# A change to a kernel

A Trainium2 kernel in raw Bass. Each change is traced through the code before it is run; then its result is given, and at the end why.

## The inputs

From the reference program:

~~~python
kernel_name = 'mk_gnn_resnorm_d4_gnn_r8_a627c1'
~~~

The reference program's inputs, by name, type and shape:

~~~text
x: float32 [6250, 48]
src: int32 [206250]
dst: int32 [206250]
edge_attr_40: float32 [206250, 40]
edge_type_8: int32 [206250]
edge_weight: float32 [206250]
edge_weight1: float32 [206250, 1]
node_type_119: int32 [6250]
node_vec: float32 [6250]
L0_gnn_weight1: float32 [8, 48, 48]
L0_gnn_weight2: float32 [8, 48, 48]
L0_gnn_bias1: float32 [48]
L0_gnn_bias2: float32 [48]
L3_gnn_W1: float32 [48, 40]
L3_gnn_b1: float32 [48]
L3_gnn_W2: float32 [48, 48]
L3_gnn_b2: float32 [48]
L3_gnn_emb: float32 [119, 32]
L3_gnn_adaptW: float32 [32, 32]
L3_gnn_gamma: float32 [48]
L3_gnn_beta: float32 [48]
~~~

## The kernel

This version passes the check below. Parts that the changes do not touch are left out, as marked.

~~~python
from contextlib import ExitStack
import numpy as np
import concourse.bass as bass
from concourse import mybir
F32 = mybir.dt.float32
BF16 = mybir.dt.bfloat16
I32 = mybir.dt.int32
U16 = mybir.dt.uint16
ALU = mybir.AluOpType
ACT = mybir.ActivationFunctionType
AX_X = mybir.AxisListType.X
PE_ONLY = (mybir.EngineType.PE,)
DVE_ONLY = (mybir.EngineType.DVE,)
ACT_ONLY = (mybir.EngineType.Activation,)
P = 128
N_NODES, FEAT, N_EDGES = 6250, 48, 206250
RELS, ATTR, EMB = 8, 40, 32
N_BUCKETS = -(-N_NODES // P)
SLOTS = N_BUCKETS + 1
# ... lines 20 to 22 left out
TILES_IN = -(-N_EDGES // P)
GROUP = 8
GROUPS = -(-(TILES_IN + N_BUCKETS) // GROUP)
TILES = GROUPS * GROUP
QUAD = 4
QUADS_IN = TILES_IN // QUAD
QUADS = TILES // QUAD
assert QUADS_IN * QUAD == TILES_IN
BANK = 512
ACC_W = 50
PER_BANK = BANK // ACC_W
ACC_BANKS = SLOTS // PER_BANK
assert ACC_BANKS * PER_BANK == SLOTS
REC = 52
R_CW, R_LO, R_DST = FEAT, FEAT + 1, FEAT + 2
META = 4
M_LO, M_IDX, M_SRC, M_NORM = range(META)
X3_MJ, X3_EMB = FEAT, FEAT + 1
X3_W = FEAT + 1 + EMB
RING = 4
RECS = 8
SPAN = 2
CHUNK = 2
CHUNKS = SLOTS // CHUNK
PAIRS = RELS // 2
CUTOFF, LN_EPS = 6.0, 1e-5
# ... lines 49 to 55 stand in the diff
            return ctx.enter_context(nc.sbuf_tensor(name, shape, dt))
        def sem(name):
            return ctx.enter_context(nc.semaphore(name))
        def dram(name, shape, dt=F32):
            return nc.dram_tensor(name, shape, dt, kind="Internal").ap()
# ... lines 61 to 63 left out
        x3_table = dram("x3_table", (NODES, X3_W))
        emb_table = dram("emb_table", (P, 2 * EMB))
        by_dst = dram("by_dst", (TILES * P, META))
        by_src = dram("by_src", (TILES * P, REC))
        ident = sb("ident", [P, P])
        before = sb("before", [P, P])
        upto = sb("upto", [P, P])
        iota = sb("iota", [P, SPAN * P])
        iota_b = sb("iota_b", [P, SPAN * P], BF16)
        ones = sb("ones", [P, P])
        zeros_b = sb("zeros_b", [P, BANK], BF16)
        default = sb("default", [P, GROUP * REC])
# ... lines 76 to 80 left out
        b2r = sb("b2r", [P, FEAT])
        embT = sb("embT", [EMB, P])
        adaptT = sb("adaptT", [EMB, EMB])
        emb_rows = sb("emb_rows", [P, 2 * EMB])
        rw1 = sb("rw1", [FEAT, PAIRS, 2 * FEAT])
# ... lines 86 to 91 stand in the diff
        zeros_c = sb("zeros_c", [P, 1])
        halfpi = sb("halfpi", [P, 1])
        big = sb("big", [P, 4 * TILES_IN])
        src_i = big[:, 0:TILES_IN].bitcast(I32)
        dst_i = sb("dst_i", [P, TILES_IN], I32)
        until_sorted = sb("until_sorted", [P, 2 * TILES_IN])
        cw = until_sorted[:, 0:TILES_IN]
        lo_src = until_sorted[:, TILES_IN:2 * TILES_IN]
        embs = until_sorted[:, 0:SLOTS * 2 * EMB].rearrange("p (b w) -> p b w", w=2 * EMB)
        row_dst = sb("row_dst", [P, TILES_IN], I32)
        row_src = sb("row_src", [P, TILES_IN], I32)
        bucket = sb("bucket", [P, TILES_IN], BF16)
        hit = big[:, TILES_IN:2 * TILES_IN].bitcast(U16).rearrange("p (s t) -> p s t", s=2)
        count = big[:, 2 * TILES_IN:3 * TILES_IN]
        scratch = big[:, 3 * TILES_IN:4 * TILES_IN]
        assert 4 * TILES_IN >= SLOTS * P
# ... lines 108 to 110 left out
        meta_b = sb("meta_b", [P, TILES, META])
        small = sb("small", [P, 8, SLOTS])
        small_i = sb("small_i", [P, SLOTS], I32)
        at_table = sb("at_table", [P, TILES], I32)
        flag = sb("flag", [P, 1], I32)
        X = sb("X", [P, SLOTS, FEAT])
        V = sb("V", [P, SLOTS, FEAT])
# ... lines 118 to 121 left out
        dinv = sb("dinv", [P, SLOTS])
        seg_max = sb("seg_max", [P, SLOTS])
        ring = sb("ring", [P, RING, GROUP, X3_W])
        ex = sb("ex", [P, 2, QUAD, SPAN * P])
# ... lines 126 to 129 left out
        W = sb("W", [P, 2, QUAD, SPAN * P])
        W_g = W[:, :, :, :].rearrange("p s j (h n) -> p s (j h) n", n=P)
        hot = row_dst[:, 0:QUAD * SPAN * P].bitcast(BF16).rearrange("p (s j n) -> p s j n", s=2, j=QUAD)
        hot_lo = sb("hot_lo", [P, 2, QUAD, P], BF16)
# ... lines 134 to 139 left out
        bt = free[:, TILES:2 * TILES]
        tens = free[:, 2 * TILES:3 * TILES]
        bt_i = free[:, 3 * TILES:4 * TILES].bitcast(I32)
        red = sb("red", [P, 2, QUAD, SPAN])
        hi_hot = sb("hi_hot", [P, 2, QUAD, SLOTS], BF16)
        ps = ctx.enter_context(nc.psum_tensor("ps", [P, 8 * BANK], F32))
        def bank(i, n=BANK, parts=P, at=0):
            return ps[0:parts, i * BANK + at:i * BANK + at + n]
# ... lines 148 to 164 left out
        s_dve = sem("s_dve")
        s_cosarg = sem("s_cosarg")
        s_cos = sem("s_cos")
# ... lines 168 to 181 left out
        s_gat = [sem(f"s_gat{i}") for i in range(RING)]
        s_w = sem("s_w")
        s_used = sem("s_used")
# ... lines 185 to 195 left out
        s_degh = sem("s_degh")
        s_deg = sem("s_deg")
        s_mask = sem("s_mask")
        s_mval = sem("s_mval")
        s_mT = sem("s_mT")
        s_red = sem("s_red")
        s_maxd = sem("s_maxd")
        s_diag = sem("s_diag")
        s_bc = sem("s_bc")
        s_bcc = sem("s_bcc")
# ... lines 206 to 212 stand in the diff
        s_ei = sem("s_ei")
        s_eir = sem("s_eir")
        s_out = sem("s_out")
        block = ctx.enter_context(nc.Block())
# ... lines 217 to 232 stand in the diff
        wgt_2 = big[:, 2320:2320 + 2 * GROUP].rearrange("p (s j) -> p s j", s=2)
# ... lines 234 to 240 stand in the diff
        def _(sp):
            def const(dst, src):
                sp.dma_start(dst, src).then_inc(s_const, 16)
                n_const[0] += 16
            sp.dma_start(dst_i[:, :], A["dst"]).then_inc(s_edges, 16)
            sp.dma_start(count_i, A["etype"]).then_inc(s_edges, 16)
            sp.dma_start(src_i, A["src"]).then_inc(s_edges, 16)
            sp.dma_start(scratch, A["norm"]).then_inc(s_edges, 16)
            sp.dma_start(cw, A["dist"]).then_inc(s_edges, 16)
            const(ident[:, :], A["const"][0])
            const(before[:, :], A["const"][1])
            const(upto[:, :], A["const"][2])
            for h in range(SPAN):
                const(iota[:, h * P:(h + 1) * P], A["const"][3 + h])
            const(first[:, :], A["const"][3 + SPAN])
# ... lines 256 to 272 left out
            sp.wait_ge(s_set, 1)
# ... lines 274 to 276 left out
            sp.dma_start(node_z[:, :], A["node_z"]).then_inc(s_node, 16)
            sp.dma_start(node_mj[:, :], A["node_mj"]).then_inc(s_node, 16)
            for c in range(CHUNKS):
                if c >= 2:
                    sp.wait_ge(s_h1p, c - 1)
                sp.dma_start(xT[:, c % 2, :], A["xT"][:, c * CHUNK * P:(c + 1) * CHUNK * P]) \
                    .then_inc(s_xT[c % 2], 16)
                if c >= 1:
                    for n in range((c - 1) * CHUNK, c * CHUNK):
                        sp.wait_ge(s_h2, n + 1)
                        sp.dma_start(h2_table[n * P * RELS:(n + 1) * P * RELS, :].rearrange("(p r) w -> p (r w)", r=RELS),
                                     h2[:, n % 2, :]).then_inc(s_h2w[n % 2], 16)
            for n in range((CHUNKS - 1) * CHUNK, SLOTS):
                sp.wait_ge(s_h2, n + 1)
                sp.dma_start(h2_table[n * P * RELS:(n + 1) * P * RELS, :].rearrange("(p r) w -> p (r w)", r=RELS),
                             h2[:, n % 2, :]).then_inc(s_h2w[n % 2], 16)
            sp.wait_ge(s_embs, 1)
            sp.dma_start(emb_table, emb_rows[:, :]).then_inc(s_embw, 16)
            dv = by_src.rearrange("(g p j) w -> p g (j w)", p=P, j=GROUP)
            sp.dma_start(dv, default[:, None, :].to_broadcast([P, GROUPS, GROUP * REC])).then_inc(s_init, 16)
            sp.wait_ge(s_plan[1], 1)
            sp.dma_start(X[:, :, :], A["x"]).then_inc(s_node, 16)
            for c in range(-(-QUADS_IN // 2)):
                n = min(2, QUADS_IN - 2 * c)
                if c >= 2:
                    sp.wait_ge(s_sp, 2 * (c - 1))
                sp.dma_start(attr[:, c % 2, 0:n * QUAD * P], A["attrT"][:, 2 * c * QUAD * P:(2 * c + n) * QUAD * P]) \
                    .then_inc(s_attr[c % 2], 16)
            sp.wait_ge(s_tab, 1)
            sp.dma_start(table_v(x1_table), X[:, :, :]).then_inc(s_tabw, 16)
            for i in range(RECS):
                sp.wait_ge(s_sc[i], 16 * QUAD * len(range(i, QUADS_IN, RECS)))
            for j in range(GROUP):
                sp.dma_start(meta_a[:, :, :].rearrange("p (g j) w -> p g j w", j=GROUP)[:, :, j, :],
                             by_src_v[:, :, j, FEAT:REC]).then_inc(s_m2, 16)
            for i in range(2):
                sp.wait_ge(s_tab, 2 + i)
                sp.dma_start(table_v(y_table[i]), V[:, :, :]).then_inc(s_tabw, 16)
            sp.wait_ge(s_tab, 4)
# ... lines 316 to 324 stand in the diff
            sp.dma_start(A["out"][full * P:N_NODES, :], X[0:N_NODES - full * P, full, :]).then_inc(s_out, 16)
            sp.wait_ge(s_out, 32)
        @block.gpsimd
        def _(pool):
            meta_b_i = meta_b[:, :, :].bitcast(I32)
            meta_a_i = meta_a[:, :, :].bitcast(I32)
            pool.wait_ge(s_flag, 1)
            halves = (slice(0, GROUPS // 2), slice(GROUPS // 2, GROUPS))
            with pool.If(pool.value_load(flag[0:1, 0:1], min_val=0, max_val=1)):
                for h in halves:
                    pool.dma_start(by_dst_v[:, h, :], default_meta[:, None, :].to_broadcast([P, GROUPS // 2, GROUP * META])) \
# ... lines 336 to 338 left out
                for t in range(TILES_IN):
                    pool.indirect_dma_start(by_dst, bass.IndirectOffsetOnAxis(ap=row_dst[:, t:t + 1], axis=0),
                                            meta_b[:, t, :], None).then_inc(s_s1, 16)
# ... lines 342 to 347 left out
            def gather(k, table, width, index):
                for g in range(GROUPS):
                    gg = k * GROUPS + g
                    if gg >= RING:
                        pool.wait_ge(s_used, 2 * (gg - RING + 1))
                    for j in range(GROUP):
                        pool.indirect_dma_start(ring[:, gg % RING, j, 0:width], None, table,
                                                bass.IndirectOffsetOnAxis(ap=index(g * GROUP + j), axis=0)) \
                            .then_inc(s_gat[gg % RING], 16)
            for i in range(2):
                pool.wait_ge(s_h2w[i], 16 * SLOTS // 2)
# ... lines 359 to 361 left out
            for q in range(QUADS_IN):
                pool.wait_ge(s_rec, q + 1)
                for j in range(QUAD):
                    t = q * QUAD + j
                    pool.indirect_dma_start(by_src, bass.IndirectOffsetOnAxis(ap=row_src[:, t:t + 1], axis=0),
# ... lines 367 to 369 left out
            pool.wait_ge(s_small, QUADS_IN)
            pool.wait_ge(s_degh, QUADS_IN)
            for b in range(SLOTS):
                pool.indirect_dma_start(embs[:, b, :], None, emb_table,
                                        bass.IndirectOffsetOnAxis(ap=node_z[:, b:b + 1], axis=0)).then_inc(s_embg, 16)
# ... lines 375 to 377 left out
            by_s = lambda t: meta_a_i[:, t, R_DST - FEAT:R_DST - FEAT + 1]
            pool.wait_ge(s_tabw, 32)
            gather(2, y_table[0], FEAT, by_s)
            pool.wait_ge(s_tabw, 48)
            gather(3, y_table[1], FEAT, by_s)
# ... lines 383 to 389 stand in the diff
        @block.tensor
        def _(pe):
            pe.wait_ge(s_const, n_const[0])
            pe.wait_ge(s_set, 4)
            pe.matmul(bank(7, EMB), embT[:, :], adaptT[:, :], start=True, stop=True).then_inc(s_embp, 1)
            pe.transpose(bank(7, EMB, at=64), embT[:, :], ident[0:EMB, 0:EMB]).then_inc(s_embp, 1)
            pe.wait_ge(s_b0in, 1)
            for i in range(4):
                mm = pe.matmul(bank(i, ICH), first[:, :], count[:, i * ICH:(i + 1) * ICH], start=True, stop=True)
            mm.then_inc(s_b0, 1)
            def relation_chunk(c):
# ... lines 401 to 403 left out
                for q in range(PAIRS):
                    mm = pe.matmul(bank(5 + q // 2, CHUNK * P, 2 * FEAT, (q % 2) * CHUNK * P), rw1[:, q, :],
                                   xT[:, c % 2, :], start=True, stop=True)
                mm.then_inc(s_h1p, 1)
                pe.wait_ge(s_h1, 2 * (c + 1))
                for i in range(CHUNK):
# ... lines 410 to 414 left out
                    for q in range(PAIRS):
                        mm = pe.matmul(bank(7 if n % 2 else 4, 2 * FEAT, P, q * 2 * FEAT), h1[:, q, i * P:(i + 1) * P],
                                       rw2[:, q, :], start=True, stop=True)
                    mm.then_inc(s_h2p, 1)
# ... lines 419 to 421 left out
            pe.matmul(bank(3, 1), ones[:, :], small[:, 6, 0:1], start=True, stop=True).then_inc(s_flagp, 1)
            def plan_sums(o):
                pe.wait_ge(s_tot[o], 1)
                tot = small[:, 0, 0:N_BUCKETS]
                pe.matmul(bank(5, N_BUCKETS), before[:, :], tot, start=True, stop=True)
                pe.matmul(bank(5, N_BUCKETS, at=64), ones[:, :], tot, start=True, stop=True)
                pe.matmul(bank(5, 1, N_BUCKETS, at=128), tot, ones[:, 0:1], start=True, stop=True).then_inc(s_pre[o], 1)
                pe.wait_ge(s_nt[o], 1)
                pe.matmul(bank(5, 1, N_BUCKETS, at=130), upto[0:N_BUCKETS, 0:N_BUCKETS], small[0:N_BUCKETS, 4, 0:1],
                          start=True, stop=True).then_inc(s_end[o], 1)
                for i in range(4):
                    pe.wait_ge(s_cmp[o], i + 1)
                    pe.matmul(bank(6, TCH), ones[0:N_BUCKETS, :], started[:, i * TCH:(i + 1) * TCH],
                              start=True, stop=True).then_inc(s_bt[o], 1)
            pe.wait_ge(s_flag, 1)
            with pe.If(pe.value_load(flag[0:1, 0:1], min_val=0, max_val=1)):
                plan_sums(0)
            pe.wait_ge(s_order, 1)
            def zero_acc():
# ... lines 441 to 452 stand in the diff
                        for h, regs in enumerate((here, after)):
                            mm = pe.matmul(ps[:, bass.ds(regs[t], width)], W[:, i, j, h * P:(h + 1) * P],
# ... lines 455 to 473 stand in the diff
            zero_acc()
            for g in range(GROUPS):
# ... lines 476 to 483 stand in the diff
                    c = q // 2
                    if q % 2 == 0:
                        pe.wait_ge(s_attr[c % 2], 16 * (c // 2 + 1))
                    if q >= 2:
                        pe.wait_ge(s_s, q - 1)
                    pe.matmul(bank(5 + q % 2, QUAD * P, FEAT), w1T[:, :],
# ... lines 490 to 492 left out
                if 0 <= r < QUADS_IN:
                    pe.wait_ge(s_s, r + 1)
                    if r >= 2:
                        pe.wait_ge(s_rec, r - 1)
                    for j in range(QUAD):
# ... lines 498 to 518 stand in the diff
                sum_quads(1, g, FEAT + 1)
            for k in (2, 3):
# ... lines 521 to 549 stand in the diff
            act.wait_ge(s_set, 4)
            for c in range(CHUNKS):
                act.wait_ge(s_h1p, c + 1)
                if c >= 1:
                    act.wait_ge(s_h2p, CHUNK * c)
                for i in range(2):
# ... lines 556 to 563 stand in the diff
                ap = ap[:, :, :] if name == "exp" else ap
# ... lines 565 to 571 stand in the diff
                    act.wait_ge(s_sp, q + 1)
                    if q >= 2:
                        act.wait_ge(s_gp, q - 1)
                    act.activation(sT[:, q % 2, :], bank(5 + q % 2, QUAD * P, FEAT), ACT.Silu,
                                   bias=b1c[:, 0:1]).then_inc(s_s, 1)
                    if q >= RECS:
                        act.wait_ge(s_sc[q % RECS], 16 * QUAD * (q // RECS))
                    ts = slice(q * QUAD, (q + 1) * QUAD)
# ... lines 580 to 608 stand in the diff
            serve()
            serve()
            for g in range(GROUPS):
                for i in range(2):
                    act.wait_ge(s_ohp, 2 * g + i + 1)
                    act.activation(oh_T[:, g % 2, 4 * i:4 * i + 4, :],
                                   bank(5 + i).rearrange("p (j n) -> p j n", j=4), ACT.Copy).then_inc(s_ohT, 1)
            serve()
            serve()
        @block.vector
        def _(dve):
            chain = [0]
            def link(ins):
                chain[0] += 1
                ins.then_inc(s_dve, 1)
                dve.wait_ge(s_dve, chain[0])
# ... lines 625 to 630 left out
            dve.tensor_copy(iota_b[:, :], iota[:, :]).then_inc(s_set, 1)
# ... lines 632 to 634 left out
            dve.tensor_copy(emb_rows[:, EMB:2 * EMB], bank(7, EMB)).then_inc(s_embs, 1)
# ... lines 636 to 646 left out
            for i in range(4):
                ts = slice(i * ICH, (i + 1) * ICH)
                dve.tensor_copy(bt[:, ts], bank(i, ICH))
                last = dve.scalar_tensor_tensor(meta_b[:, ts, M_LO], bank(i, ICH), -float(P), dst_i[:, ts],
                                                ALU.mult, ALU.add)
            link(last)
            link(dve.memset(bt[:, TILES_IN:TILES], float(N_BUCKETS - 1)))
            def columns(row, after, link):
                link(dve.tensor_scalar(bt_i, bt, float(after), 205.0, ALU.add, ALU.mult))
                link(dve.tensor_scalar(bt_i, bt_i, 11, None, ALU.logical_shift_right))
                link(dve.tensor_copy(tens, bt_i))
                link(dve.tensor_scalar(tens, tens, float(BANK - PER_BANK * ACC_W), float(after * ACC_W),
                                       ALU.mult, ALU.add))
                r = slice(row, row + 1)
                link(dve.scalar_tensor_tensor(at_table[r, :], bt[r, :], float(ACC_W), tens[r, :], ALU.mult, ALU.add))
# ... lines 662 to 669 stand in the diff
            link(dve.tensor_scalar(small[:, 6, 1:2], small[:, 6, 1:2], 0.0, None, ALU.is_lt))
            dve.tensor_tensor(small[:, 6, 0:1], small[:, 6, 0:1], small[:, 6, 1:2], ALU.add).then_inc(s_flagin, 1)
            for n in range(SLOTS):
                if n == 1:
                    dst_columns(link)
# ... lines 675 to 677 left out
                dve.tensor_copy(h2[:, n % 2, :], bank(7 if n % 2 else 4, RELS * FEAT)).then_inc(s_h2, 1)
            dve.wait_ge(s_flagp, 1)
            dve.tensor_scalar(flag[:, :], bank(3, 1), 0.5, None, ALU.is_gt).then_inc(s_flag, 1)
            def split(key, lo_out, link):
                link(dve.tensor_scalar(scratch_i, key, P.bit_length() - 1, None, ALU.logical_shift_right))
                yield
                link(dve.tensor_copy(bucket[:, :], scratch_i))
# ... lines 685 to 689 left out
            def totals(o, link):
# ... lines 691 to 694 left out
                dve.tensor_copy(small[:, 1, 0:N_BUCKETS], small[:, 0, 0:N_BUCKETS]).then_inc(s_tot[o], 1)
            def tables(o, link):
# ... lines 697 to 710 left out
                dve.tensor_copy(small[0:N_BUCKETS, 4, 0:1], one).then_inc(s_nt[o], 1)
# ... lines 712 to 723 left out
            def ranks(o, rows, link):
# ... lines 725 to 742 left out
                dve.tensor_tensor(rows, scratch_i, count_i, ALU.bitwise_or).then_inc(s_plan[o], 1)
                dve.wait_ge(s_plan[o], 1)
            def cutoff(link):
# ... lines 746 to 763 left out
                dve.tensor_tensor(cw, cw, count, ALU.min).then_inc(s_cosarg, 1)
                yield
                dve.wait_ge(s_cos, 1)
# ... lines 767 to 785 left out
            def asked():
                ask[0] += 1
                dve.wait_ge(s_sr, ask[0])
            def bc(ap):
                return ap[:, :, None].to_broadcast([P, SLOTS, FEAT])
            def layernorm(out, last=None):
# ... lines 792 to 798 left out
                dve.tensor_scalar(mean, mean, 1.0 / FEAT, LN_EPS, ALU.mult, ALU.add).then_inc(s_sq, 1)
# ... lines 800 to 806 left out
            def weights(k):
                for g in range(GROUPS):
                    gg = k * GROUPS + g
                    dve.wait_ge(s_used, 2 * (gg - 1))
                    for j in range(GROUP):
                        last = dve.tensor_scalar(W_g[:, gg % 2, j, :], iota[:, 0:P],
                                                 meta_a[:, g * GROUP + j, R_LO - FEAT:R_LO - FEAT + 1], None,
                                                 ALU.is_equal)
                    last.then_inc(s_w, 2)
            dve.wait_ge(s_order, 1)
            dve.tensor_copy(red[:, 0, 0:1, 0], zeros_c[:, 0:1]).then_inc(s_epi, 1)
            early = [split(src_i, lo_src, link), cutoff(link), totals(1, link)]
            late = [ranks(1, row_src[:, :], link)]
            def steps(queue, n):
                while queue and n > 0:
                    try:
                        next(queue[0])
# ... lines 824 to 829 stand in the diff
                    if q >= 2:
                        dve.wait_ge(s_used, q - 1)
                    for j in range(QUAD):
                        t = q * QUAD + j
# ... lines 834 to 839 stand in the diff
                    steps(early, 1000)
# ... lines 841 to 857 stand in the diff
                last = dve.tensor_tensor(banks(V)[:, k], acc[:, k, :, 0:FEAT],
                                         rb2[:, None, :].to_broadcast([P, PER_BANK, FEAT]), ALU.add)
            last.then_inc(s_epi, 1)
            dve.wait_ge(s_epi, 2)
            link(dve.scalar_tensor_tensor(V[:, :, :], V[:, :, :], 0.0, X[:, :, :], ALU.max, ALU.add))
# ... lines 863 to 883 stand in the diff
                    dve.wait_ge(s_small, r + 1)
# ... lines 885 to 907 stand in the diff
                for j in range(QUAD):
                    last = dve.tensor_scalar(hot[:, q % 2, j, :], iota_b[:, :],
                                             meta_b[:, q * QUAD + j, M_LO:M_LO + 1], None, ALU.is_equal)
                link(last)
                dve.wait_ge(s_ex, q + 1)
                dve.scalar_tensor_tensor(W[:, q % 2, :, :], ex[:, q % 2, :, :], 1.0, hot[:, q % 2, :, :],
                                         ALU.min, ALU.mult).then_inc(s_w, 1)
            dve.wait_ge(s_used, 4 * GROUPS)
            link(dve.tensor_scalar(small[:, 5, :].rearrange("p (k s) -> p k s", k=ACC_BANKS), acc[:, :, :, FEAT],
                                   1e-30, None, ALU.max))
            link(dve.reciprocal(small[:, 5, :], small[:, 5, :]))
            for k in range(ACC_BANKS):
                inv = small[:, 5, k * PER_BANK:(k + 1) * PER_BANK]
                last = dve.tensor_tensor(banks(V)[:, k], acc[:, k, :, 0:FEAT],
                                         inv[:, :, None].to_broadcast([P, PER_BANK, FEAT]), ALU.mult)
            last.then_inc(s_epi, 1)
            dve.wait_ge(s_epi, 3)
            dve.tensor_scalar(Q[:, :, :], V[:, :, :], 0.0, None, ALU.min).then_inc(s_sq, 1)
# ... lines 926 to 930 left out
            dve.tensor_tensor(V[:, :, :], X[:, :, :], bc(dinv[:, :]), ALU.mult).then_inc(s_tab, 1)
            dve.wait_ge(s_m2, 16 * GROUP)
            for k in (2, 3):
                weights(k)
                dve.wait_ge(s_used, 2 * (k + 1) * GROUPS)
                dve.wait_ge(s_tabw, 16 * k)
                dve.wait_ge(s_tab, k)
                for i in range(ACC_BANKS):
                    last = dve.tensor_tensor(banks(V)[:, i], acc[:, i, :, 0:FEAT], banks(V)[:, i], ALU.add)
                last.then_inc(s_epi, 1)
                dve.wait_ge(s_epi, k + 2)
                link(dve.tensor_tensor(V[:, :, :], V[:, :, :], bc(dinv[:, :]), ALU.mult))
                if k == 2:
                    dve.tensor_tensor(V[:, :, :], V[:, :, :], bc(dinv[:, :]), ALU.mult).then_inc(s_tab, 1)
            link(dve.tensor_tensor(V[:, :, :], V[:, :, :], X[:, :, :], ALU.add))
            layernorm(X[:, :, :])
            dve.wait_ge(s_embg, 16 * SLOTS)
            for k in range(ACC_BANKS):
                last = dve.tensor_copy(emb_of_v[:, k, :, 0:EMB], embs[:, k * PER_BANK:(k + 1) * PER_BANK, 0:EMB])
            link(last)
# ... lines 951 to 979 stand in the diff
                dve.tensor_tensor(m, m, wgt[:, :, None].to_broadcast(full), ALU.mult).then_inc(s_w, 2)
            dve.wait_ge(s_used, 10 * GROUPS)
            link(dve.tensor_scalar(small[:, 5, :].rearrange("p (k s) -> p k s", k=ACC_BANKS), acc[:, :, :, FEAT],
                                   1e-8, None, ALU.max))
            link(dve.reciprocal(small[:, 5, :], small[:, 5, :]))
            for k in range(ACC_BANKS):
                inv = small[:, 5, k * PER_BANK:(k + 1) * PER_BANK]
                last = dve.tensor_tensor(banks(V)[:, k], acc[:, k, :, 0:FEAT],
                                         inv[:, :, None].to_broadcast([P, PER_BANK, FEAT]), ALU.mult)
            link(last)
            link(dve.tensor_tensor(V[:, :, :], V[:, :, :], X[:, :, :], ALU.add))
            layernorm(V[:, :, :])
            row = [P, SLOTS, FEAT]
            link(dve.tensor_tensor(V[:, :, :], V[:, :, :], gamma[:, None, :].to_broadcast(row), ALU.mult))
            link(dve.tensor_tensor(V[:, :, :], V[:, :, :], beta[:, None, :].to_broadcast(row), ALU.add))
            link(dve.tensor_tensor(V[:, :, :], V[:, :, :], X[:, :, :], ALU.add))
            layernorm(X[:, :, :])
            dve.tensor_copy(red[:, 0, 0:1, 0], zeros_c[:, 0:1]).then_inc(s_tab, 1)
def kernel(**inputs):
# ... lines 999 to 1020 left out
    arrays = {
# ... lines 1022 to 1032 left out
        "const": np.stack([np.eye(P, dtype=f), (i[:, None] < i[None, :]).astype(f),
                           (i[:, None] <= i[None, :]).astype(f)]
                          + [np.tile((h * P + i).astype(f), (P, 1)) for h in range(SPAN)]
                          + [np.tile((i == 0).astype(f)[:, None], (1, P))]),
        "tile_no": np.tile(np.arange(TILES, dtype=f), (N_BUCKETS, 1)),
        "default": default_rec.reshape(P, GROUP * REC),
        "default_meta": np.tile(np.array([-1, 0, 0, 0], f), (P, GROUP)),
# ... lines 1040 to 1048 left out
~~~

## The check

Each version is built for the chip and then run in the instruction-level simulator with its race detector on. The run must end, and the outputs must be finite and agree with the reference within bounds. A version can fail by a data race, a semaphore race, a deadlock, NaN or inf, wrong values, a read of memory that it has not written, or a refusal by the build. The simulator fills memory that was never written with NaN and refuses most reads of bytes that still belong to an earlier tile.

## Change 1, to the kernel above

~~~diff
--- before.py
+++ after.py
@@ -49,7 +49,7 @@
 NEG = -float(2.0 ** 126)
 TCH = TILES // 4
 ICH = TILES_IN // 4
-AT_DST, AT_SRC, AT_NEXT, AT_MAX = 0, 32, 64, 96
+AT_DST, AT_SRC, AT_NEXT, AT_BUCKET = 0, 32, 64, 96
 def build(nc, A):
     with ExitStack() as ctx:
         def sb(name, shape, dt=F32):
@@ -86,6 +86,7 @@
         rw2 = sb("rw2", [2 * FEAT, PAIRS, 2 * FEAT])
         rb1 = sb("rb1", [2 * FEAT, 1])
         rb2 = sb("rb2", [P, FEAT])
+        seg_run = sb("seg_run", [P, SLOTS])
         order_mark = sb("order_mark", [P, 1])
         gamma = sb("gamma", [P, FEAT])
         beta = sb("beta", [P, FEAT])
@@ -206,7 +207,9 @@
         s_ex = sem("s_ex")
         s_sq = sem("s_sq")
         s_sr = sem("s_sr")
-        s_recl = [sem(f"s_recl{i}") for i in range(2)]
+        s_recl = [sem(f"s_recl{i}") for i in range(3)]
+        s_dinv = sem("s_dinv")
+        s_prod = sem("s_prod")
         s_oh = sem("s_oh")
         s_ohp = sem("s_ohp")
         s_ohT = sem("s_ohT")
@@ -217,16 +220,17 @@
         n_const = [0]
         asks = []
         PLAN_AT = GROUPS // 3
-        DEG_FROM = 4
-        def degree_quads(g):
-            return [q for q in (2 * (g - DEG_FROM), 2 * (g - DEG_FROM) + 1) if 0 <= q < QUADS_IN]
-        assert 2 * (GROUPS - DEG_FROM) >= QUADS_IN
+        COS_AT = 12
+        MAX_EARLY = GROUPS
+        assert QUADS - MAX_EARLY == QUADS // 2
         by_dst_v = by_dst.rearrange("(g p j) w -> p g (j w)", p=P, j=GROUP)
         by_src_v = by_src.rearrange("(g p j) w -> p g j w", p=P, j=GROUP)
         def table_v(t):
             return t.rearrange("(b p) w -> p b w", p=P)
         oh_T = ex[:, :, :, :].rearrange("p s j (h n) -> p s (j h) n", n=P)
-        rec_in = big[:, 0:2 * GROUP * REC].rearrange("p (s j w) -> p s j w", s=2, j=GROUP)
+        meta_f = meta_b[:, :, :].rearrange("p t w -> p (t w)")
+        W3 = meta_f[:, 0:4 * GROUP * P].rearrange("p (s j n) -> p s j n", s=4, j=GROUP)
+        rec_in = meta_f[:, 4096:4096 + 3 * GROUP * REC].rearrange("p (s j w) -> p s j w", s=3, j=GROUP)
         msg = big[:, 1024:1024 + 2 * GROUP * ACC_W].rearrange("p (s j w) -> p s j w", s=2, j=GROUP)
         prod = big[:, 2048:2048 + GROUP * EMB].rearrange("p (j w) -> p j w", j=GROUP)
         adapt = big[:, 2304:2304 + GROUP]
@@ -234,7 +238,6 @@
         emb_of = big[:, 2560:2560 + ACC_BANKS * BANK]
         emb_of_v = emb_of.rearrange("p (k c) -> p k c", c=BANK)[:, :, 0:PER_BANK * ACC_W] \
             .rearrange("p k (s w) -> p k s w", w=ACC_W)
-        seg_run = big[:, 0:SLOTS * P].rearrange("p (b n) -> p b n", n=P)[:, :, 0]
         REQ = [("sqrt", small[:, 3, :]), ("sqrt", small[:, 7, :]), ("exp", Q), ("sqrt", small[:, 3, :]),
                ("sqrt", small[:, 3, :]), ("sqrt", small[:, 3, :]), ("sqrt", small[:, 3, :])]
         @block.sync
@@ -316,9 +319,9 @@
             sp.dma_start(table_v(x3_table)[:, :, 0:FEAT], X[:, :, :]).then_inc(s_tabw, 16)
             sp.dma_start(table_v(x3_table)[:, :, FEAT:X3_W], embs[:, :, EMB - 1:2 * EMB]).then_inc(s_tabw, 16)
             for g in range(GROUPS):
-                if g >= 2:
-                    sp.wait_ge(s_eir, g - 1)
-                sp.dma_start(rec_in[:, g % 2, :, :], by_src_v[:, g, :, :]).then_inc(s_recl[g % 2], 16)
+                if g >= 3:
+                    sp.wait_ge(s_eir, g - 2)
+                sp.dma_start(rec_in[:, g % 3, :, :], by_src_v[:, g, :, :]).then_inc(s_recl[g % 3], 16)
             sp.wait_ge(s_tab, 5)
             full = N_NODES // P
             sp.dma_start(A["out"][0:full * P, :].rearrange("(b p) w -> p b w", p=P), X[:, 0:full, :]).then_inc(s_out, 16)
@@ -383,7 +386,7 @@
             pool.wait_ge(s_tabw, 80)
             gather(4, x3_table, X3_W, by_s)
         def offsets(engines, row, t0, n):
-            top = (N_BUCKETS - 1) * P if row == AT_MAX else (ACC_BANKS - 1) * BANK + (PER_BANK - 1) * ACC_W
+            top = N_BUCKETS - 1 if row == AT_BUCKET else (ACC_BANKS - 1) * BANK + (PER_BANK - 1) * ACC_W
             return nc.values_load_multi_w_load_instructions(
                 at_table[row:row + 1, t0:t0 + n], engines=engines, min_val=0, max_val=top,
                 skip_runtime_bounds_check_because="made from bucket numbers that are clamped")[1]
@@ -441,12 +444,24 @@
                 for i in range(ACC_BANKS):
                     pe.matmul(bank(i, BANK), zeros_b[:, 0:P], zeros_b[:, :], start=True, stop=False,
                               skip_group_check=True)
+            def transpose_logits(h, bank_no, lag):
+                q, u = h // 2, h % 2
+                pe.wait_ge(s_mval, q + 1)
+                if h >= lag:
+                    pe.wait_ge(s_red, h - lag + 1)
+                for j in range(2):
+                    for n in range(SPAN):
+                        mm = pe.transpose(bank(bank_no, P, at=(2 * j + n) * P),
+                                          ex[:, q % 2, 2 * u + j, n * P:(n + 1) * P], ident[:, :])
+                mm.then_inc(s_mT, 1)
             def sum_quads(k, g, width):
                 gg = k * GROUPS + g
                 here = offsets(PE_ONLY, AT_DST, g * GROUP, GROUP)
                 after = offsets(PE_ONLY, AT_NEXT, g * GROUP, GROUP)
                 pe.wait_ge(s_gat[gg % RING], 16 * GROUP * (gg // RING + 1))
                 for i in range(2):
+                    if k == 0:
+                        transpose_logits(2 * g + i, 7, 1)
                     pe.wait_ge(s_w, 2 * gg + i + 1)
                     for j in range(QUAD):
                         t = i * QUAD + j
@@ -455,19 +470,19 @@
                                            ring[:, gg % RING, t, 0:width], start=False, stop=False,
                                            skip_group_check=True)
                     mm.then_inc(s_used, 1)
-            def sum_group(k, g, width, rhs):
+            def sum_group(k, g, width, rhs, weights, slots):
                 gg = k * GROUPS + g
                 regs = offsets(PE_ONLY, AT_SRC, g * GROUP, GROUP)
                 pe.wait_ge(s_gat[gg % RING], 16 * GROUP * (gg // RING + 1))
                 pe.wait_ge(s_w, 2 * gg + 2)
                 for j in range(GROUP):
-                    mm = pe.matmul(ps[:, bass.ds(regs[j], width)], W_g[:, gg % 2, j, :], rhs(gg, j),
+                    mm = pe.matmul(ps[:, bass.ds(regs[j], width)], weights[:, gg % slots, j, :], rhs(gg, j),
                                    start=False, stop=False, skip_group_check=True)
                 mm.then_inc(s_used, 2)
             def degree(q):
                 pe.wait_ge(s_degh, q + 1)
                 for j in range(QUAD):
-                    mm = pe.matmul(bank(7, SLOTS), hot_lo[:, q % 2, j, :], hi_hot[:, q % 2, j, :],
+                    mm = pe.matmul(bank(2, SLOTS), hot_lo[:, q % 2, j, :], hi_hot[:, q % 2, j, :],
                                    start=(q == 0 and j == 0), stop=(q == QUADS_IN - 1 and j == QUAD - 1))
                 mm.then_inc(s_deg, 1)
             pe.wait_ge(s_epi, 1)
@@ -476,8 +491,6 @@
                 sum_quads(0, g, FEAT)
                 if g == PLAN_AT:
                     plan_sums(1)
-                for q in degree_quads(g):
-                    degree(q)
             pe.wait_ge(s_epi, 2)
             for q in range(QUADS + 1):
                 if q < QUADS_IN:
@@ -498,21 +511,15 @@
                         mm = pe.matmul(bank(7 if r % 2 else 4, FEAT, at=j * FEAT), sT[:, r % 2, j * P:(j + 1) * P],
                                        w2T[:, :], start=True, stop=True)
                     mm.then_inc(s_gp, 1)
-                if r >= 0:
-                    pe.wait_ge(s_mval, r + 1)
-                    if r >= 2:
-                        pe.wait_ge(s_red, r - 1)
-                    for j in range(QUAD):
-                        for h in range(SPAN):
-                            mm = pe.transpose(bank(2 * (r % 2) + j // 2, P, at=(2 * (j % 2) + h) * P),
-                                              ex[:, r % 2, j, h * P:(h + 1) * P], ident[:, :])
-                    mm.then_inc(s_mT, 1)
+                    degree(r)
+                if q < QUADS:
+                    transpose_logits(2 * MAX_EARLY + q, q % 2, 1 if q == 0 else 2)
             for b in range(SLOTS):
                 pe.wait_ge(s_diag, b + 1)
                 if b >= 2:
                     pe.wait_ge(s_bcc, b - 1)
                 pe.matmul(bank(5 + b % 2, P), ones[:, :], W[:, b % 2, 0, 0:P], start=True, stop=True).then_inc(s_bc, 1)
-            pe.wait_ge(s_red, QUADS)
+            pe.wait_ge(s_dinv, 1)
             pe.wait_ge(s_rec, QUADS_IN)
             zero_acc()
             for g in range(GROUPS):
@@ -521,29 +528,30 @@
                 pe.wait_ge(s_epi, k + 1)
                 zero_acc()
                 for g in range(GROUPS):
-                    sum_group(k, g, FEAT, lambda gg, j: ring[:, gg % RING, j, 0:FEAT])
+                    sum_group(k, g, FEAT, lambda gg, j: ring[:, gg % RING, j, 0:FEAT], W_g, 2)
             pe.wait_ge(s_epi, 5)
             zero_acc()
-            for g in range(GROUPS + 1):
-                if g < GROUPS:
-                    gg = 4 * GROUPS + g
-                    pe.wait_ge(s_oh, g + 1)
-                    if g >= 1:
-                        pe.wait_ge(s_ohT, 2 * g)
+            for g in range(-1, GROUPS + 1):
+                n = g + 1
+                if n < GROUPS:
+                    pe.wait_ge(s_oh, n + 1)
+                    if n >= 1:
+                        pe.wait_ge(s_ohT, 2 * n)
                     for j in range(GROUP):
-                        mm = pe.transpose(bank(5 + j // 4, P, at=(j % 4) * P), W_g[:, gg % 2, j, :], ident[:, :])
+                        mm = pe.transpose(bank(5 + j // 4, P, at=(j % 4) * P), W3[:, n % 4, j, :], ident[:, :])
                         if j % 4 == 3:
                             mm.then_inc(s_ohp, 1)
+                if 0 <= g < GROUPS:
                     eregs = offsets(PE_ONLY, AT_SRC, g * GROUP, GROUP)
                     pe.wait_ge(s_ohT, 2 * g + 2)
                     if g >= 1:
-                        pe.wait_ge(s_eir, g)
+                        pe.wait_ge(s_prod, g)
                     for j in range(GROUP):
-                        mm = pe.matmul(bank(7, EMB, at=j * EMB), oh_T[:, g % 2, j, :], emb_of[:, bass.ds(eregs[j], EMB)],
-                                       start=True, stop=True)
+                        mm = pe.matmul(bank(7, EMB, at=j * EMB), oh_T[:, g % 2, j, :],
+                                       emb_of[:, bass.ds(eregs[j], EMB)], start=True, stop=True)
                     mm.then_inc(s_ei, 1)
                 if g >= 1:
-                    sum_group(4, g - 1, FEAT + 1, lambda gg, j: msg[:, gg % 2, j, 0:FEAT + 1])
+                    sum_group(4, g - 1, FEAT + 1, lambda gg, j: msg[:, gg % 2, j, 0:FEAT + 1], W3, 4)
         @block.scalar
         def _(act):
             act.wait_ge(s_const, n_const[0])
@@ -556,8 +564,6 @@
                     act.activation(h1[:, 2 * i:2 * i + 2, :],
                                    bank(5 + i, 2 * CHUNK * P, 2 * FEAT).rearrange("p (q n) -> p q n", q=2),
                                    ACT.Relu, bias=rb1[:, 0:1]).then_inc(s_h1, 1)
-            act.wait_ge(s_cosarg, 1)
-            act.activation(cw, cw, ACT.Sin, bias=halfpi[:, 0:1], scale=-float(np.pi) / CUTOFF).then_inc(s_cos, 1)
             served = [0]
             def serve():
                 name, ap = REQ[served[0]]
@@ -565,7 +571,21 @@
                 served[0] += 1
                 act.wait_ge(s_sq, served[0])
                 act.activation(ap, ap, ACT.Exp if name == "exp" else ACT.Sqrt, bias=zeros_c[:, 0:1]).then_inc(s_sr, 1)
-            serve()
+            def masked_logits(q):
+                act.wait_ge(s_mask, q + 1)
+                if q >= 2:
+                    act.wait_ge(s_mT, 2 * (q - 1))
+                for j in range(QUAD):
+                    t = q * QUAD + j
+                    a = act.activation(ex[:, q % 2, j, :], hot[:, q % 2, j, :], ACT.Identity,
+                                       bias=meta_b[:, t, M_NORM:M_NORM + 1])
+                a.then_inc(s_mval, 1)
+            for q in range(COS_AT):
+                masked_logits(q)
+            act.wait_ge(s_cosarg, 1)
+            act.activation(cw, cw, ACT.Sin, bias=halfpi[:, 0:1], scale=-float(np.pi) / CUTOFF).then_inc(s_cos, 1)
+            for q in range(COS_AT, MAX_EARLY):
+                masked_logits(q)
             serve()
             for q in range(QUADS):
                 if q < QUADS_IN:
@@ -580,29 +600,24 @@
                     act.activation(rec[:, q % RECS, :, R_CW:R_LO + 1].rearrange("p j w -> p w j"),
                                    until_sorted[:, :].rearrange("p (w t) -> p w t", w=2)[:, :, ts], ACT.Copy)
                     act.activation(rec_i[:, q % RECS, :, R_DST], dst_i[:, ts], ACT.Copy).then_inc(s_small, 1)
-                act.wait_ge(s_mask, q + 1)
-                if q >= 2:
-                    act.wait_ge(s_mT, q - 1)
-                for j in range(QUAD):
-                    t = q * QUAD + j
-                    a = act.activation(ex[:, q % 2, j, :], hot[:, q % 2, j, :], ACT.Identity,
-                                       bias=meta_b[:, t, M_NORM:M_NORM + 1])
-                a.then_inc(s_mval, 1)
+                if q % 2 == 0:
+                    masked_logits(MAX_EARLY + q // 2)
             act.wait_ge(s_maxd, 1)
             for b in range(SLOTS):
                 if b >= 2:
                     act.wait_ge(s_bc, b - 1)
                 act.activation(W[:, b % 2, 0, 0:P], ident[:, :], ACT.Copy, scale=seg_max[:, b:b + 1]).then_inc(s_diag, 1)
+            serve()
             act.wait_ge(s_bcc, SLOTS)
             for g in range(GROUPS):
-                regs = offsets(ACT_ONLY, AT_MAX, g * GROUP, GROUP)
+                regs = offsets(ACT_ONLY, AT_BUCKET, g * GROUP, GROUP)
                 for i in range(2):
                     q = 2 * g + i
                     if q >= 2:
                         act.wait_ge(s_w, 2 * GROUPS + q - 1)
                     for j in range(QUAD):
                         t = q * QUAD + j
-                        a = act.activation(ex[:, i, j, :], big[:, bass.ds(regs[i * QUAD + j], SPAN * P)], ACT.Exp,
+                        a = act.activation(ex[:, i, j, :], big[:, bass.ds(regs[i * QUAD + j] * P, SPAN * P)], ACT.Exp,
                                            scale=-1.0, bias=meta_b[:, t, M_NORM:M_NORM + 1])
                     a.then_inc(s_ex, 1)
             serve()
@@ -662,8 +677,8 @@
             def dst_columns(link):
                 columns(AT_DST, 0, link)
                 columns(AT_NEXT, 1, link)
-                r = slice(AT_MAX, AT_MAX + 1)
-                link(dve.tensor_scalar(at_table[r, :], bt[r, :], float(P), None, ALU.mult))
+                r = slice(AT_BUCKET, AT_BUCKET + 1)
+                link(dve.tensor_copy(at_table[r, :], bt[r, :]))
             link(dve.tensor_reduce(small[:, 6, 0:1], meta_b[:, real, M_LO], AX_X, ALU.max))
             link(dve.tensor_reduce(small[:, 6, 1:2], meta_b[:, real, M_LO], AX_X, ALU.min))
             link(dve.tensor_scalar(small[:, 6, 0:1], small[:, 6, 0:1], float(SPAN * P), None, ALU.is_ge))
@@ -824,6 +839,27 @@
                         n -= 1
                     except StopIteration:
                         queue.pop(0)
+            def mask(q):
+                if q >= 2:
+                    dve.wait_ge(s_mval, q - 1)
+                for j in range(QUAD):
+                    last = dve.tensor_scalar(hot[:, q % 2, j, :], iota_b[:, :],
+                                             meta_b[:, q * QUAD + j, M_LO:M_LO + 1], NEG, ALU.not_equal, ALU.mult)
+                last.then_inc(s_mask, 1)
+            regs_of = {}
+            def take_maxima(h, bank_no):
+                q, u = h // 2, h % 2
+                if u == 0:
+                    regs_of[0] = offsets(DVE_ONLY, AT_BUCKET, q * QUAD, QUAD)
+                dve.wait_ge(s_mT, h + 1)
+                dve.tensor_reduce(red[:, h % 2, 0:2, :], bank(bank_no).rearrange("p (j h n) -> p j h n", j=2, h=SPAN),
+                                  AX_X, ALU.max).then_inc(s_red, 1)
+                dve.wait_ge(s_red, h + 1)
+                for j in range(2):
+                    at = seg_run[:, bass.ds(regs_of[0][2 * u + j], SPAN)]
+                    link(dve.tensor_tensor(at, at, red[:, h % 2, j, :], ALU.max))
+            link(dve.memset(seg_run[:, :], NEG))
+            mask(0)
             for g in range(GROUPS):
                 for i in range(2):
                     q = 2 * g + i
@@ -834,6 +870,10 @@
                         last = dve.tensor_scalar(W[:, i, j, :], iota[:, :], meta_b[:, t, M_LO:M_LO + 1],
                                                  meta_b[:, t, M_NORM:M_NORM + 1], ALU.is_equal, ALU.mult)
                     last.then_inc(s_w, 1)
+                    if i == 0:
+                        mask(g + 1)
+                    if q >= 1:
+                        take_maxima(q - 1, 7)
                 if g < PLAN_AT:
                     steps(early, 4 if g == 0 else 1)
                 elif g == PLAN_AT:
@@ -841,17 +881,8 @@
                     tables(1, link)
                 else:
                     steps(late, 2 if g % 4 == 0 else 1)
-                for q in degree_quads(g):
-                    if q >= 2:
-                        dve.wait_ge(s_deg, q - 1)
-                    for j in range(QUAD):
-                        t = q * QUAD + j
-                        dve.tensor_scalar(hot_lo[:, q % 2, j, :], iota_b[:, 0:P], lo_src[:, t:t + 1], None, ALU.is_equal)
-                    dve.tensor_tensor(hi_hot[:, q % 2, :, :],
-                                      bucket[:, q * QUAD:(q + 1) * QUAD][:, :, None].to_broadcast([P, QUAD, SLOTS]),
-                                      iota_b[:, None, 0:SLOTS].to_broadcast([P, QUAD, SLOTS]),
-                                      ALU.is_equal).then_inc(s_degh, 1)
             steps(late, 1000)
+            take_maxima(2 * GROUPS - 1, 7)
             dve.wait_ge(s_used, 2 * GROUPS)
             dve.wait_ge(s_node, 48)
             for k in range(ACC_BANKS):
@@ -863,21 +894,20 @@
             layernorm(X[:, :, :])
             dve.tensor_copy(red[:, 0, 0:1, 0], zeros_c[:, 0:1]).then_inc(s_tab, 1)
             dve.memset(ring[:, :, :, FEAT], 1.0)
-            dve.wait_ge(s_deg, QUADS_IN)
-            dve.tensor_scalar(small[:, 7, :], bank(7, SLOTS), 1.0, None, ALU.add).then_inc(s_sq, 1)
-            asked()
-            link(dve.reciprocal(dinv[:, :], small[:, 7, :]))
             link(dve.memset(rec[:, :, :, REC - 1], 0.0))
-            link(dve.memset(big[:, 0:SLOTS * P], NEG))
             for q in range(QUADS + 2):
-                if q < QUADS:
+                if q % 2 == 0 and MAX_EARLY + q // 2 + 1 < QUADS:
+                    mask(MAX_EARLY + q // 2 + 1)
+                if q < QUADS_IN:
                     if q >= 2:
-                        dve.wait_ge(s_mval, q - 1)
+                        dve.wait_ge(s_deg, q - 1)
                     for j in range(QUAD):
                         t = q * QUAD + j
-                        last = dve.tensor_scalar(hot[:, q % 2, j, :], iota_b[:, :], meta_b[:, t, M_LO:M_LO + 1], NEG,
-                                                 ALU.not_equal, ALU.mult)
-                    last.then_inc(s_mask, 1)
+                        dve.tensor_scalar(hot_lo[:, q % 2, j, :], iota_b[:, 0:P], lo_src[:, t:t + 1], None, ALU.is_equal)
+                    dve.tensor_tensor(hi_hot[:, q % 2, :, :],
+                                      bucket[:, q * QUAD:(q + 1) * QUAD][:, :, None].to_broadcast([P, QUAD, SLOTS]),
+                                      iota_b[:, None, 0:SLOTS].to_broadcast([P, QUAD, SLOTS]),
+                                      ALU.is_equal).then_inc(s_degh, 1)
                 r = q - 2
                 if 0 <= r < QUADS_IN:
                     dve.wait_ge(s_gp, r + 1)
@@ -885,23 +915,17 @@
                     dve.tensor_tensor(rec[:, r % RECS, :, 0:FEAT],
                                       bank(7 if r % 2 else 4, QUAD * FEAT).rearrange("p (j w) -> p j w", j=QUAD),
                                       b2r[:, None, :].to_broadcast([P, QUAD, FEAT]), ALU.add).then_inc(s_rec, 1)
-                if r >= 0:
-                    if r % 2 == 0:
-                        regs = offsets(DVE_ONLY, AT_MAX, r * QUAD, GROUP)
-                    dve.wait_ge(s_mT, r + 1)
-                    dve.tensor_reduce(red[:, r % 2, :, :],
-                                      ps[:, 2 * (r % 2) * BANK:(2 * (r % 2) + 2) * BANK]
-                                      .rearrange("p (j h n) -> p j h n", j=QUAD, h=SPAN), AX_X, ALU.max).then_inc(s_red, 1)
-                    dve.wait_ge(s_red, r + 1)
-                    for j in range(QUAD):
-                        at = big[:, bass.ds(regs[(r % 2) * QUAD + j], SPAN * P)] \
-                            .rearrange("p (h n) -> p h n", h=SPAN)[:, :, 0]
-                        link(dve.tensor_tensor(at, at, red[:, r % 2, j, :], ALU.max))
-            link(dve.tensor_scalar(small[:, 6, :], seg_run, NEG / 2, None, ALU.is_gt))
-            dve.tensor_tensor(seg_max[:, :], seg_run, small[:, 6, :], ALU.mult).then_inc(s_maxd, 1)
+                if 0 <= q - 1 < QUADS:
+                    take_maxima(2 * MAX_EARLY + q - 1, (q - 1) % 2)
+            link(dve.tensor_scalar(small[:, 6, :], seg_run[:, :], NEG / 2, None, ALU.is_gt))
+            dve.tensor_tensor(seg_max[:, :], seg_run[:, :], small[:, 6, :], ALU.mult).then_inc(s_maxd, 1)
             for b in range(SLOTS):
                 dve.wait_ge(s_bc, b + 1)
                 dve.tensor_copy(big[:, b * P:(b + 1) * P], bank(5 + b % 2, P)).then_inc(s_bcc, 1)
+            dve.wait_ge(s_deg, QUADS_IN)
+            dve.tensor_scalar(small[:, 7, :], bank(2, SLOTS), 1.0, None, ALU.add).then_inc(s_sq, 1)
+            asked()
+            dve.reciprocal(dinv[:, :], small[:, 7, :]).then_inc(s_dinv, 1)
             for q in range(QUADS):
                 qq = QUADS + q
                 dve.wait_ge(s_used, qq - 1)
@@ -951,29 +975,34 @@
             dve.tensor_copy(embs[:, :, EMB - 1], node_mj[:, :]).then_inc(s_tab, 1)
             def one_hots(g):
                 gg = 4 * GROUPS + g
-                dve.wait_ge(s_recl[g % 2], 16 * (g // 2 + 1))
-                dve.wait_ge(s_used, 2 * (gg - 1))
+                dve.wait_ge(s_recl[g % 3], 16 * (g // 3 + 1))
+                dve.wait_ge(s_used, 2 * (gg - 3))
                 for j in range(GROUP):
-                    last = dve.tensor_scalar(W_g[:, gg % 2, j, :], iota[:, 0:P], rec_in[:, g % 2, j, R_LO:R_LO + 1], None,
+                    last = dve.tensor_scalar(W3[:, gg % 4, j, :], iota[:, 0:P], rec_in[:, g % 3, j, R_LO:R_LO + 1], None,
                                              ALU.is_equal)
                 last.then_inc(s_oh, 1)
             one_hots(0)
+            one_hots(1)
             for g in range(GROUPS):
                 gg = 4 * GROUPS + g
-                if g + 1 < GROUPS:
-                    one_hots(g + 1)
+                if g + 2 < GROUPS:
+                    one_hots(g + 2)
+                else:
+                    dve.wait_ge(s_used, 2 * (gg - 1))
                 dve.wait_ge(s_gat[gg % RING], 16 * GROUP * (gg // RING + 1))
                 rows = ring[:, gg % RING, :, :]
+                rin = rec_in[:, g % 3, :, :]
                 wgt = wgt_2[:, g % 2, :]
                 dve.wait_ge(s_ei, g + 1)
-                dve.tensor_tensor(wgt, rec_in[:, g % 2, :, R_CW], rows[:, :, X3_MJ], ALU.mult)
+                dve.tensor_tensor(wgt, rin[:, :, R_CW], rows[:, :, X3_MJ], ALU.mult)
                 dve.tensor_copy(msg[:, gg % 2, :, FEAT], rows[:, :, X3_MJ])
-                link(dve.tensor_tensor(prod, bank(7, GROUP * EMB).rearrange("p (j w) -> p j w", j=GROUP),
-                                       rows[:, :, X3_EMB:X3_W], ALU.mult))
+                dve.tensor_tensor(prod, bank(7, GROUP * EMB).rearrange("p (j w) -> p j w", j=GROUP),
+                                  rows[:, :, X3_EMB:X3_W], ALU.mult).then_inc(s_prod, 1)
+                dve.wait_ge(s_prod, g + 1)
                 link(dve.tensor_reduce(adapt, prod, AX_X, ALU.add))
                 m = msg[:, gg % 2, :, 0:FEAT]
                 full = [P, GROUP, FEAT]
-                dve.tensor_tensor(m, rec_in[:, g % 2, :, 0:FEAT], adapt[:, :, None].to_broadcast(full), ALU.add) \
+                dve.tensor_tensor(m, rin[:, :, 0:FEAT], adapt[:, :, None].to_broadcast(full), ALU.add) \
                     .then_inc(s_eir, 1)
                 dve.wait_ge(s_eir, g + 1)
                 link(dve.tensor_tensor(m, m, rows[:, :, 0:FEAT], ALU.mult))
~~~

### Trace

1. Hunks in order.
 - `AT_MAX` becomes `AT_BUCKET`, row 96 of `at_table`.
 - `seg_run` becomes its own [P, 50] tensor.
 - `s_recl` grows to three; `s_dinv` and `s_prod` are new.
 - `COS_AT`, `MAX_EARLY`, `W3` and `rec_in` (both in `meta_b`) are new or moved.
 - The SP record load uses three slots.
 - PE: `transpose_logits` runs in phase 0 on bank 7 and later on banks 0/1; degree moves to bank 2; phase 4 is reordered.
 - ACT: `masked_logits` partly runs in phase 0, Sin moves behind 12 of them, and one `serve()` moves.
 - DVE: `mask` and `take_maxima` are split out, degree one-hots move, `dinv` moves, one-hots run two groups ahead, and the `big` memset goes.

2. Sizes. `TILES_IN`=1612, `QUADS_IN`=403, `GROUPS`=208, `TILES`=1664, `QUADS`=416. The assert gives 416-208=208, true. `meta_f` is 6656 words; `W3` takes 0..4095 and `rec_in` 4096..5343, so they fit and are disjoint. Bucket values reach 48: `seg_run[48:50]` fits 50, and 48*128+256=6400 fits `big` (6448). SBUF growth is 200 bytes per partition.

3. Are all quads masked once? `mask(0)`, then `mask(g+1)` gives 1..208; the late loop gives 209 at q=0 up to 415 at q=412. `masked_logits` covers 0..207, then 208..415 at even q. Halves 0..415 run in phase 0 and 416..831 late. Counts agree.

4. Slot reuse. `mask(q)` waits `s_mval` q-1, so quad q-2 has left `hot`. `masked_logits(q)` waits `s_mT` 2(q-1), so both halves of q-2 have left `ex`. On bank 7, half h waits `s_red` h, so the reduce of h-1 has finished reading. PE meanwhile sums in banks 0-4 and plans in 5/6, so no bank is shared. Updates to `seg_run` are linked one by one after the NEG memset. `hot` lies in `row_dst`, read by Pool's sort; DVE first waits `s_order`. Its producer is left out, but `meta_b` must already be final behind that same wait.

5. Does phase 0 cycle? At g=5, PE half 10 needs `s_mval` 6, so `mask(5)` (DVE g=4), and `s_red` 10, from `take_maxima(9)` at DVE g=5, i=0. The preceding W write needs `s_used` 9; PE has given 10. Half 11 needs `take_maxima(10)` at i=1, whose W write needs `s_used` 10. At g=207, half 415 needs `take_maxima(414)`; the final `take_maxima(415)` follows the loop. At g=69, PE reaches `plan_sums(1)` after half 139, which needs `take_maxima(138)`, issued before `tables`. No cycle.

6. Can Sin deadlock? ACT does quads 0..11, then waits `s_cosarg`. DVE group 12, i=1, needs quad 12, so `s_cosarg` must be issued by group 11. Conversely, `dve.wait_ge(s_cos, 1)` needs quad 11, so `mask(11)`, issued in group 10. `steps` makes four calls in group 0 and one in each later group, so call n>4 falls in group n-4. A `StopIteration` costs no count. If cosarg is call n, the wait is call n+1, requiring 13 <= n <= 15. `split` shows one yield and `cutoff` one after cosarg; the others are left out. If the printed link/yield alternation continued through the 5 and 18 omitted lines, `split` would have 4 yields and `cutoff` 9 before cosarg, making n=14. That is consistent with the window, but not proved by printed lines.

7. Late loop, with the omitted `r` taken as q-1 from the bound `QUADS + 1`. At q=100, PE issues w1, then degree(99), which needs DVE iteration 99, then half 516. That half needs quad 258, made by ACT at iteration 100 after Silu(100), whose `s_sp` PE has just supplied; its mask came at DVE iteration 98. `s_red` 515 comes from `take_maxima(514)` in DVE iteration 99. DVE iteration 100 waits `s_deg` 99, from PE iteration 99. At q=0, lag 1 asks `s_red` 416; q=1 asks 416 on untouched bank 1; q=2 asks 417, freeing bank 0. Ends: DVE q=416 takes half 831. Closed.

8. Bank 2 and `dinv`. Degree starts only after `s_epi` 2, when DVE has read the accumulators. Gate outputs use 4/7 and w1 uses 5/6, so bank 2's accumulation survives. DVE reads it after `s_deg` 403, and PE's next `zero_acc` waits `s_dinv`, after the ACT square root. The maxima reads of banks 0/1 precede that on DVE too. DVE's much later read of `dinv` follows `s_used` 832, which PE reaches only after `s_dinv`; the same-engine hazard closes by that wait. ACT serves in the order layernorm, `small[:,7]`, exp, matching `REQ`. The second serve follows all diagonals, so the `bcc` loop can finish first.

9. Removed memset of `big`: the 50 `bcc` copies write all 6400 columns before ACT's Exp, gated by `s_bcc` 50. Pool's gather into `embs` still waits `s_degh` 403, now later, so the last `lo_src` read is covered; the `s_degh` increment is on DVE after the `hot_lo` writes. Pool's record scatter precedes that wait, so DVE is not blocked by it.

10. Moved buffers in `meta_b`. The last bias and `M_LO` reads are in phase 1; SP waits `s_tab` 4 and DVE has waited for all phase 3 sums, so both new writers follow. `rec_in` slot g%3 waits `s_eir` g-2, after group g-3's last record read. Each slot has its own semaphore, as the Trainium skill asks of in-flight DMAs: one semaphore per slot and the full multiple of 16.

11. Phase 4. 832%4=0, so `gg % 4` on DVE equals `n % 4` on PE. Overwriting W3 waits `s_used` 2(gg-3), the completed sum of gg-4. `msg` has two slots: `one_hots(g+2)` waits 2(gg-1), just the needed sum of gg-2; the `else` supplies it for the last two trips. PE at g=100 needs `s_oh` 102 (DVE trip 99) and `s_prod` 100 (trip 99). DVE trip 100 needs the sum of group 98, done in PE trip 99. SP's record 102 needs `s_eir` 100, also trip 99. No cycle.

12. Phase 4 banks. Transposes into 5/6 wait `s_ohT` 2n. ACT overwrites `oh_T` slot g%2 after `s_ohp` from PE trip g-1, issued after group g-2's matmuls; the Trainium skill says matmuls start and complete in program order. Bank 7 waits `s_prod` g, the increment on its sole reader, and DVE waits `s_prod` before reducing `prod`. At the end n=208 is skipped and trip 208 sums group 207.

13. Weighing: no printed line gives a race, an unwritten read or a wrong value. The tightest access is the Sin insertion, where a deadlock is possible only if the unseen yield count leaves the window; the printed alternation suggests its centre. The riskiest new storage use is `W3` in `meta_b`, closed by the completed phase 3 sums and `dve.wait_ge(s_used, 2 * (gg - 3))`. The forecast is a pass.

Verdict before the run: it passes the check (chance of passing: 79 in 100).

### Result

The version passed the check.

## Why change 1 passed

A near version failed with a data race:

~~~text
PsumBankConflict: PSUM bank conflict (core 0): DVE READ(ps) and the earlier PE WRITE(ps) both use PSUM bank 7, partitions 0-31, and nothing orders them: the earlier instruction is PE instruction #17367 and engine DVE is only synchronized with PE instructions through #17353.
Prior Instruction I-121817 :  PE Matmult out=[dt.float32@ps_set+4000:[[4096, 128], [1, 32]]] in=[dt.float32@big_set:R[PE_tmp_121815][[6448, 128], [1, 32]], dt.float32@ex_set+1664:[[2048, 128], [1, 128]]] start_tensor_calc=True stop_tensor_calc=True tile_size=(128, 128) tile_position=(0, 0) 
[cut]
~~~

From that version to this one:

~~~diff
--- before.py
+++ after.py
@@ -210,4 +210,5 @@
         s_recl = [sem(f"s_recl{i}") for i in range(3)]
         s_dinv = sem("s_dinv")
+        s_prod = sem("s_prod")
         s_oh = sem("s_oh")
         s_ohp = sem("s_ohp")
@@ -544,8 +545,8 @@
                     eregs = offsets(PE_ONLY, AT_SRC, g * GROUP, GROUP)
                     pe.wait_ge(s_ohT, 2 * g + 2)
-                    if g >= 2:
-                        pe.wait_ge(s_eir, g - 1)
+                    if g >= 1:
+                        pe.wait_ge(s_prod, g)
                     for j in range(GROUP):
-                        mm = pe.matmul(bank(7, EMB, at=((g % 2) * GROUP + j) * EMB), oh_T[:, g % 2, j, :],
+                        mm = pe.matmul(bank(7, EMB, at=j * EMB), oh_T[:, g % 2, j, :],
                                        emb_of[:, bass.ds(eregs[j], EMB)], start=True, stop=True)
                     mm.then_inc(s_ei, 1)
@@ -996,6 +997,7 @@
                 dve.tensor_tensor(wgt, rin[:, :, R_CW], rows[:, :, X3_MJ], ALU.mult)
                 dve.tensor_copy(msg[:, gg % 2, :, FEAT], rows[:, :, X3_MJ])
-                link(dve.tensor_tensor(prod, bank(7, GROUP * EMB, at=(g % 2) * GROUP * EMB)
-                                       .rearrange("p (j w) -> p j w", j=GROUP), rows[:, :, X3_EMB:X3_W], ALU.mult))
+                dve.tensor_tensor(prod, bank(7, GROUP * EMB).rearrange("p (j w) -> p j w", j=GROUP),
+                                  rows[:, :, X3_EMB:X3_W], ALU.mult).then_inc(s_prod, 1)
+                dve.wait_ge(s_prod, g + 1)
                 link(dve.tensor_reduce(adapt, prod, AX_X, ALU.add))
                 m = msg[:, gg % 2, :, 0:FEAT]
~~~

The easiest place to break was bank 7 in phase 4: `bank(7, EMB, at=j * EMB)` receives each group's embedding rows while DVE may still be reading the previous group's. PE waits `pe.wait_ge(s_prod, g)` before group g's matmuls. `s_prod` is incremented by the `prod` multiply, the printed phase 4 reader of that bank, so groups 0..g-1 have been read. In the other direction `dve.wait_ge(s_ei, g + 1)` holds the read until the last matmul of group g.

The near version split the bank into two halves by `g % 2` and waited only for `s_eir` at g-1, which covers groups 0..g-2. PE could therefore write group g into one half while DVE read group g-1 from the other. The message names a PE write at `ps` word 4000. Bank 7 starts at 3584, and 416 = 13*32, so this is the odd half with j=5. The DVE read is likely the multiply of the even group before it; the message does not print it.

The deciding rule comes from the message and from the Trainium skill's PSUM page: two engines conflict on one bank in the same partitions, even at disjoint columns. Column halves of one bank are therefore no double buffer. On the chip this version is not run.

The trace in hindsight. The forecast was right. Step 12 decided it: bank 7 waits `s_prod` g, on its sole reader. Step 13 named `W3` as the riskiest storage, while the near version failed at bank 7, which step 12 had already closed. Step 6 rested on left-out yields: the needed window 13 to 15 for the call that issues `s_cosarg`, and the guess of 14, recount correctly. The pass settles that no deadlock occurs there, though not the exact count. Step 4 left the producer of `s_order` unseen, and step 7 assumed r is q-1; the run reported no fault there.

To carry over. When a change lets TensorE write one group's PSUM result while VectorE reads another's, check the wait by bank and partitions, not by column range: where the two groups share a bank and partitions, it must cover the last read of the immediately preceding group.
